# A change to a kernel

A Trainium2 kernel in raw Bass. Each change is traced through the code before it is run; then its result is given, and at the end why.

## The inputs

From the reference program:

~~~python
kernel_name = 'mk_dlrm_tower_d1_rec_r8_a422c8'
~~~

The reference program's inputs, by name, type and shape:

~~~text
r_dense_x: float32 [512, 128]
ids: int32 [512, 26]
tbl_0: float32 [125000, 128]
tbl_1: float32 [12500, 128]
tbl_2: float32 [12500, 128]
tbl_3: float32 [1250, 128]
tbl_4: float32 [1250, 128]
tbl_5: float32 [1000, 128]
tbl_6: float32 [1000, 128]
tbl_7: float32 [12500, 128]
tbl_8: float32 [12500, 128]
tbl_9: float32 [12500, 128]
tbl_10: float32 [12500, 128]
tbl_11: float32 [1000, 128]
tbl_12: float32 [1000, 128]
tbl_13: float32 [12500, 128]
tbl_14: float32 [1250, 128]
tbl_15: float32 [1250, 128]
tbl_16: float32 [1000, 128]
tbl_17: float32 [1000, 128]
tbl_18: float32 [1000, 128]
tbl_19: float32 [1000, 128]
tbl_20: float32 [1250, 128]
tbl_21: float32 [12500, 128]
tbl_22: float32 [1250, 128]
tbl_23: float32 [1250, 128]
tbl_24: float32 [1250, 128]
tbl_25: float32 [1250, 128]
W_top1: float32 [479, 512]
b_top1: float32 [512]
W_top2: float32 [512, 256]
b_top2: float32 [256]
W_top3: float32 [256, 1]
~~~

## The kernel

This version passes the check below.

~~~python
import numpy as np
import concourse.bass as bass
from concourse import mybir
from contextlib import ExitStack
B = 512
D = 128
F = 26
NF = F + 1
PAIRS = NF * (NF - 1) // 2
H1, H2 = 512, 256
P = 128
QP = 32
QUADS = P // QP
PICKED = [5, 6, 11, 12]
GATHERED = [f for f in range(F) if f not in PICKED]
VECTORS = GATHERED + [F] + PICKED
PICKED_ROWS = 1000
PICK_K = 8
PICK_P = PICKED_ROWS // PICK_K
TILE_B = 128
TURNS = B // TILE_B
UNIT_B = 64
UNITS = TILE_B // UNIT_B
FPG = P // UNIT_B
GATHERS = len(GATHERED) // FPG
SLOTS = UNITS * GATHERS
GPT = 4
TPT = -(-GATHERS // GPT)
TILES = UNITS * TPT
ET_BANKS = 3
HX = 1 + len(PICKED)
CLASS_B = UNIT_B // QUADS
GW = 28
JB = GW // QUADS
N1 = H1 // P
N2 = H2 // P
LAST = TURNS - 1
def interaction_kernel(nc, x, ids, base, picked_ids, picked_row, picked_tables, table, w1z, w1x, b1, w2, b2, w3, out):
    fp32 = mybir.dt.float32
    bf16 = mybir.dt.bfloat16
    fp16 = mybir.dt.float16
    i32 = mybir.dt.int32
    ALU = mybir.AluOpType
    ACT = mybir.ActivationFunctionType
    ctx = ExitStack()
    with ctx:
        def sb(name, shape, dt=fp32):
            return ctx.enter_context(nc.sbuf_tensor(name, shape, dt))
        def pb(name, shape):
            return ctx.enter_context(nc.psum_tensor(name, shape, fp32))
        def sem(name):
            return ctx.enter_context(nc.semaphore(name))
        ids_sb = sb("ids_sb", [P, TURNS * SLOTS], i32)
        base_sb = sb("base_sb", [P, GATHERS], i32)
        idx_all = sb("idx_all", [P, (TURNS + 1) * SLOTS], i32)
        idx_now = sb("idx_now", [P, UNITS, GATHERS], i32)
        rows = sb("rows", [P, SLOTS, D])
        pid_i = sb("pid_i", [PICK_P, len(PICKED) * B], i32)
        pid = sb("pid", [PICK_P, len(PICKED) * B], fp16)
        prow = sb("prow", [PICK_P, PICK_K])
        tab = [sb(f"tab{k}", [PICK_P, PICK_K, D]) for k in range(len(PICKED))]
        res = [sb(f"res{k}", [PICK_P, PICK_K, D]) for k in range(2)]
        low = [sb(f"low{k}", [PICK_P, PICK_K, D], bf16) for k in range(2)]
        onehot = [sb(f"onehot{k}", [PICK_P, PICK_K, B], bf16) for k in range(2)]
        x_rows = sb("x_rows", [P, B // P, D])
        hx = sb("hx", [P, HX, B])
        ident = sb("ident", [P, P])
        ct = sb("ct", [P, UNITS, UNIT_B, QP])
        z = sb("z", [P, JB, TILE_B])
        w1z_sb = sb("w1z_sb", [P, JB, H1])
        w1x_sb = sb("w1x_sb", [D, H1])
        w2_sb = sb("w2_sb", [P, N1, H2])
        w3_sb = sb("w3_sb", [P, N2])
        b1_sb = sb("b1_sb", [P, N1])
        b2_sb = sb("b2_sb", [P, N2])
        h1 = sb("h1", [P, N1, TILE_B])
        h2 = sb("h2", [P, N2, TILE_B])
        y_sb = sb("y_sb", [1, TILE_B + B])
        p_et = [pb(f"p_et{k}", [P, 512]) for k in range(ET_BANKS)]
        p_gram = [pb(f"p_gram{u}", [P, CLASS_B, GW]) for u in range(UNITS)]
        p_mlp = [pb(f"p_mlp{k}", [P, 4, TILE_B]) for k in range(3)]
        p_h1 = [p_mlp[n * 2 // N1][:, n % (N1 // 2), :] for n in range(N1)]
        p_h2 = [p_mlp[2][:, 0, :], p_mlp[0][:, 2, :]]
        p_y = p_mlp[2][0:1, 1, :]
        s_ids = sem("s_ids")
        s_pid = sem("s_pid")
        s_tab = [sem(f"s_tab{k}") for k in range(len(PICKED))]
        s_x = sem("s_x")
        s_w = sem("s_w")
        s_idx_all = sem("s_idx_all")
        s_idx = [sem(f"s_idx{u}") for u in range(UNITS)]
        s_units = sem("s_units")
        s_row = [sem(f"s_row{g}") for g in range(SLOTS)]
        s_ident = sem("s_ident")
        s_zero = sem("s_zero")
        s_pid16 = sem("s_pid16")
        s_res = sem("s_res")
        s_low = sem("s_low")
        s_onehot = sem("s_onehot")
        s_picked = sem("s_picked")
        s_xp = sem("s_xp")
        s_hx = sem("s_hx")
        s_et = [sem(f"s_et{t}") for t in range(TILES)]
        s_ct = [sem(f"s_ct{t}") for t in range(TILES)]
        s_cx = [sem(f"s_cx{u}") for u in range(UNITS)]
        s_gram = [sem(f"s_gram{u}") for u in range(UNITS)]
        s_z_dve = [sem(f"s_z_dve{u}") for u in range(UNITS)]
        s_z_act = [sem(f"s_z_act{u}") for u in range(UNITS)]
        s_h1p = [sem(f"s_h1p{k}") for k in range(2)]
        s_h1_dve = sem("s_h1_dve")
        s_h1_act = sem("s_h1_act")
        s_h2p = sem("s_h2p")
        s_h2_dve = sem("s_h2_dve")
        s_h2_act = sem("s_h2_act")
        s_yp = sem("s_yp")
        s_y = sem("s_y")
        s_out = sem("s_out")
        block = ctx.enter_context(nc.Block())
        def done(i):
            return i + 2
        def y_done(m):
            return m + 3
        def gathers_of(t):
            return range(t * GPT, min((t + 1) * GPT, GATHERS))
        def samples_of(m):
            if isinstance(m, int) and m >= LAST:
                return slice((m - LAST) * UNIT_B, (m - LAST + 1) * UNIT_B)
            return slice(0, TILE_B)
        def copy_tiles(engine, copy, mine, i, u):
            engine.wait_ge(s_gram[u], done(i - 1))
            for t in range(TPT):
                tile = u * TPT + t
                if tile % 2 != mine:
                    continue
                engine.wait_ge(s_et[tile], done(i))
                f0, n = t * GPT * FPG, FPG * len(gathers_of(t))
                src = p_et[tile % ET_BANKS][:, 0:n * UNIT_B].rearrange("p (f s) -> p s f", s=UNIT_B)
                copy(ct[:, u, :, f0:f0 + n], src).then_inc(s_ct[tile], 1)
        def copy_z(engine, copy, i, u, classes, finished):
            engine.wait_ge(s_gram[u], done(i))
            engine.wait_ge(s_h1p[0], done(i - 1))
            for s in classes:
                for j in range(QUADS):
                    b0 = u * UNIT_B + s * CLASS_B
                    last = copy(z[QP * j:QP * (j + 1), :, b0:b0 + CLASS_B],
                                p_gram[u][QP * s:QP * (s + 1), :, JB * j:JB * (j + 1)].rearrange("p b g -> p g b"))
            last.then_inc(finished[u], 1)
        @block.sync
        def _(sp):
            sp.dma_start(ids_sb[:], ids).then_inc(s_ids, 16)
            sp.dma_start(pid_i[:], picked_ids.broadcast_to([PICK_P, len(PICKED) * B])).then_inc(s_pid, 16)
            for k in range(0, len(PICKED)):
                sp.dma_start(tab[k][:], picked_tables[k]).then_inc(s_tab[k], 16)
            sp.dma_start(w1z_sb[:], w1z).then_inc(s_w, 16)
            sp.dma_start(w2_sb[:], w2).then_inc(s_w, 16)
            sp.wait_ge(s_y, y_done(LAST + 1))
            sp.dma_start(out, y_sb[:, TILE_B:]).then_inc(s_out, 16)
            sp.wait_ge(s_out, 16)
        @block.gpsimd
        def _(pool):
            nc.gpsimd.memset(ident[:], 0.0).then_inc(s_ident, 1)
            pool.wait_ge(s_ident, 1)
            nc.gpsimd.affine_select(out=ident[:], in_=ident[:], compare_op=ALU.not_equal, fill=1.0, base=0,
                                    pattern=[[-1, P]], channel_multiplier=1).then_inc(s_ident, 1)
            with pool.Fori(0, TURNS) as i:
                for u in range(UNITS):
                    pool.wait_ge(s_idx[u], i + 1)
                    pool.sem_inc(s_units, 1)
                    for g in range(GATHERS):
                        slot = u * GATHERS + g
                        pool.indirect_dma_start(
                            out=rows[:, slot, :], out_offset=None, in_=table,
                            in_offset=bass.IndirectOffsetOnAxis(ap=idx_now[:, u, g:g + 1], axis=0),
                        ).then_inc(s_row[slot], 16)
        @block.vector
        def _(dve):
            nc.vector.memset(idx_all[:, TURNS * SLOTS:], 0).then_inc(s_idx_all, 1)
            dve.wait_ge(s_ids, 32)
            nc.vector.tensor_tensor(
                idx_all[:, 0:TURNS * SLOTS].rearrange("p (v g) -> p v g", g=GATHERS),
                ids_sb[:].rearrange("p (v g) -> p v g", g=GATHERS),
                base_sb[:].rearrange("p (a g) -> p a g", a=1).broadcast_to([P, TURNS * UNITS, GATHERS]),
                ALU.add).then_inc(s_idx_all, 1)
            dve.wait_ge(s_idx_all, 2)
            for u in range(UNITS):
                nc.vector.tensor_copy(idx_now[:, u, :], idx_all[:, u * GATHERS:(u + 1) * GATHERS]).then_inc(s_idx[u], 1)
            for s in [*s_ct[0::2], *s_z_dve, s_y]:
                dve.sem_inc(s, 1)
            nc.vector.memset(h1[:], 0.0).then_inc(s_h1_dve, 1)
            nc.vector.memset(ct[:], 0.0).then_inc(s_zero, 1)
            for k in range(len(PICKED)):
                if k >= 2:
                    dve.wait_ge(s_picked, k - 1)
                dve.wait_ge(s_tab[k], 16)
                top = tab[k][:].bitcast(bf16).rearrange("p k (d h) -> p k d h", h=2)[:, :, :, 1]
                mid = res[k % 2][:].bitcast(bf16).rearrange("p k (d h) -> p k d h", h=2)[:, :, :, 1]
                nc.vector.tensor_tensor(res[k % 2][:], tab[k][:], top, ALU.subtract).then_inc(s_res, 1)
                if k == 0:
                    dve.wait_ge(s_pid16, 1)
                for c in range(PICK_K):
                    nc.vector.tensor_scalar(onehot[k % 2][:, c, :], pid[:, k * B:(k + 1) * B], prow[:, c:c + 1], None,
                                            ALU.is_equal).then_inc(s_onehot, 1)
                    if c == 0:
                        dve.wait_ge(s_res, k + 1)
                        nc.vector.tensor_tensor(low[k % 2][:], res[k % 2][:], mid, ALU.subtract).then_inc(s_low, 1)
            def relu_h1(m):
                c = samples_of(m)
                dve.wait_ge(s_h2p, done(m - 1))
                dve.wait_ge(s_h1p[0], done(m))
                for n in range(N1 // 2):
                    last = nc.vector.tensor_scalar(h1[:, n, c], p_h1[n][:, c], b1_sb[:, n:n + 1], 0.0, ALU.add, ALU.max)
                last.then_inc(s_h1_dve, 1)
            def relu_h2(m):
                c = samples_of(m)
                dve.wait_ge(s_yp, y_done(m - 1))
                dve.wait_ge(s_h2p, done(m))
                nc.vector.tensor_scalar(h2[:, 0, c], p_h2[0][:, c], b2_sb[:, 0:1], 0.0, ALU.add,
                                        ALU.max).then_inc(s_h2_dve, 1)
            def copy_y(m, at, n):
                dve.wait_ge(s_yp, y_done(m))
                nc.vector.tensor_copy(y_sb[0:1, at], p_y[:, samples_of(m)]).then_inc(s_y, 1)
            def unit(i, u, more):
                copy_tiles(dve, nc.vector.tensor_copy, 0, i, u)
                if more:
                    for t in range(TPT):
                        dve.wait_ge(s_et[u * TPT + t], done(i))
                    nc.vector.tensor_copy(idx_now[:, u, :], idx_all[:, bass.ds((i + 1) * SLOTS + u * GATHERS, GATHERS)])\
                        .then_inc(s_idx[u], 1)
                copy_z(dve, nc.vector.tensor_copy, i, u, range(0, QUADS, 2), s_z_dve)
            dve.wait_ge(s_zero, 1)
            dve.wait_ge(s_w, 16 * 6)
            with dve.Fori(0, LAST) as i:
                for u in range(UNITS):
                    unit(i, u, True)
                relu_h2(i - 1)
                relu_h1(i)
                copy_y(i - 1, bass.ds(i * TILE_B, TILE_B), TILE_B)
            unit(LAST, 0, False)
            relu_h2(LAST - 1)
            relu_h1(LAST)
            copy_y(LAST - 1, slice(LAST * TILE_B, TURNS * TILE_B), TILE_B)
            relu_h2(LAST)
            copy_y(LAST, slice(TURNS * TILE_B, TURNS * TILE_B + UNIT_B), UNIT_B)
            unit(LAST, 1, False)
            relu_h1(LAST + 1)
            relu_h2(LAST + 1)
            copy_y(LAST + 1, slice(TURNS * TILE_B + UNIT_B, (TURNS + 1) * TILE_B), UNIT_B)
        @block.scalar
        def _(act):
            act.dma_start(base_sb[:], base).then_inc(s_ids, 16)
            act.dma_start(prow[:], picked_row).then_inc(s_pid, 16)
            act.dma_start(x_rows[:], x).then_inc(s_x, 16)
            act.dma_start(w1x_sb[:], w1x).then_inc(s_w, 16)
            act.dma_start(w3_sb[:], w3).then_inc(s_w, 16)
            act.dma_start(b1_sb[:], b1).then_inc(s_w, 16)
            act.dma_start(b2_sb[:], b2).then_inc(s_w, 16)
            for s in [*s_ct[1::2], *s_cx, *s_z_act, s_h1_act]:
                act.sem_inc(s, 1)
            act.wait_ge(s_pid, 32)
            nc.scalar.copy(pid[:], pid_i[:]).then_inc(s_pid16, 1)
            act.wait_ge(s_xp, 1)
            nc.scalar.copy(hx[:, 0, :], p_mlp[2][:].rearrange("p n b -> p (n b)")).then_inc(s_hx, 1)
            for k in range(len(PICKED)):
                act.wait_ge(s_picked, k + 1)
                nc.scalar.copy(hx[:, 1 + k, :], p_et[k % ET_BANKS][:]).then_inc(s_hx, 1)
            def relu_h1(m):
                c = samples_of(m)
                act.wait_ge(s_h2p, done(m - 1))
                act.wait_ge(s_h1p[1], done(m))
                for n in range(N1 // 2, N1):
                    last = nc.scalar.activation(h1[:, n, c], p_h1[n][:, c], ACT.Relu, bias=b1_sb[:, n:n + 1])
                last.then_inc(s_h1_act, 1)
            def relu_h2(m):
                c = samples_of(m)
                act.wait_ge(s_yp, y_done(m - 1))
                act.wait_ge(s_h2p, done(m))
                nc.scalar.activation(h2[:, 1, c], p_h2[1][:, c], ACT.Relu, bias=b2_sb[:, 1:2]).then_inc(s_h2_act, 1)
            def unit(i, u):
                act.wait_ge(s_gram[u], done(i - 1))
                nc.scalar.copy(ct[:, u, :, len(GATHERED):NF],
                               hx[:, :, bass.ds(i * TILE_B + u * UNIT_B, UNIT_B)].rearrange("p v s -> p s v"))\
                    .then_inc(s_cx[u], 1)
                copy_tiles(act, nc.scalar.copy, 1, i, u)
                copy_z(act, nc.scalar.copy, i, u, range(1, QUADS, 2), s_z_act)
            act.wait_ge(s_zero, 1)
            act.wait_ge(s_hx, HX)
            act.wait_ge(s_w, 16 * 6)
            with act.Fori(0, LAST) as i:
                for u in range(UNITS):
                    unit(i, u)
                relu_h2(i - 1)
                relu_h1(i)
            unit(LAST, 0)
            relu_h2(LAST - 1)
            relu_h1(LAST)
            relu_h2(LAST)
            unit(LAST, 1)
            relu_h1(LAST + 1)
            relu_h2(LAST + 1)
        @block.tensor
        def _(pe):
            for s in [*s_et, *s_gram, *s_h1p, s_yp]:
                pe.sem_inc(s, 1)
            pe.wait_ge(s_ident, 2)
            pe.wait_ge(s_x, 16)
            for t in range(B // P):
                last = nc.tensor.transpose(p_mlp[2][:, t, :], x_rows[:, t, :], ident[:])
            last.then_inc(s_xp, 1)
            for k in range(len(PICKED)):
                if k >= ET_BANKS:
                    pe.wait_ge(s_hx, 2 + k - ET_BANKS)
                top = tab[k][:].bitcast(bf16).rearrange("p k (d h) -> p k d h", h=2)[:, :, :, 1]
                mid = res[k % 2][:].bitcast(bf16).rearrange("p k (d h) -> p k d h", h=2)[:, :, :, 1]
                for c in range(PICK_K):
                    pe.wait_ge(s_onehot, k * PICK_K + c + 1)
                    for n, part in enumerate((top, mid, low[k % 2])):
                        if c == 0 and n == 1:
                            pe.wait_ge(s_res, k + 1)
                        if c == 0 and n == 2:
                            pe.wait_ge(s_low, k + 1)
                        last = nc.tensor.matmul(p_et[k % ET_BANKS][:], part[:, c, :], onehot[k % 2][:, c, :],
                                                start=(c == 0 and n == 0), stop=(c == PICK_K - 1 and n == 2))
                last.then_inc(s_picked, 1)
            def transposes(i, u):
                for t in range(TPT):
                    tile = u * TPT + t
                    before = (tile - ET_BANKS) % TILES
                    pe.wait_ge(s_ct[before], done(i) if before < tile else done(i - 1))
                    for k, g in enumerate(gathers_of(t)):
                        slot = u * GATHERS + g
                        pe.wait_ge(s_row[slot], 16 * (i + 1))
                        last = nc.tensor.transpose(p_et[tile % ET_BANKS][:, k * P:(k + 1) * P], rows[:, slot, :],
                                                   ident[:])
                    last.then_inc(s_et[tile], 1)
            def products(i, u):
                for t in range(TPT):
                    pe.wait_ge(s_ct[u * TPT + t], done(i))
                pe.wait_ge(s_cx[u], done(i))
                pe.wait_ge(s_z_dve[u], done(i - 1))
                pe.wait_ge(s_z_act[u], done(i - 1))
                for b in range(CLASS_B):
                    for s in range(QUADS):
                        v = ct[:, u, s * CLASS_B + b, :]
                        last = nc.tensor.matmul(p_gram[u][QP * s:QP * (s + 1), b, :], v, v[:, 0:GW],
                                                start=True, stop=True)
                last.then_inc(s_gram[u], 1)
            def layer1(m, units, x_at):
                c = samples_of(m)
                turn = LAST if isinstance(m, int) else m
                pe.wait_ge(s_h1_act, done(m - 1))
                for n in [*range(N1 // 2, N1), *range(N1 // 2)]:
                    if n == 0:
                        pe.wait_ge(s_h1_dve, done(m - 1))
                        pe.wait_ge(s_h2_act, done(m - 1))
                    nc.tensor.matmul(p_h1[n][:, c], w1x_sb[:, n * P:(n + 1) * P], hx[:, 0, x_at],
                                     start=True, stop=False)
                    if n == N1 // 2:
                        for u in units:
                            pe.wait_ge(s_z_dve[u], done(turn))
                            pe.wait_ge(s_z_act[u], done(turn))
                    for g in range(JB):
                        last = nc.tensor.matmul(p_h1[n][:, c], w1z_sb[:, g, n * P:(n + 1) * P], z[:, g, c],
                                                start=False, stop=(g == JB - 1))
                    if n == N1 - 1:
                        last.then_inc(s_h1p[1], 1)
                last.then_inc(s_h1p[0], 1)
            def layer2(m):
                c = samples_of(m)
                pe.wait_ge(s_y, y_done(m - 1))
                pe.wait_ge(s_h1_dve, done(m))
                pe.wait_ge(s_h1_act, done(m))
                for n in range(N2):
                    for k in range(N1):
                        last = nc.tensor.matmul(p_h2[n][:, c], w2_sb[:, k, n * P:(n + 1) * P], h1[:, k, c],
                                                start=(k == 0), stop=(k == N1 - 1))
                last.then_inc(s_h2p, 1)
            def layer3(m):
                c = samples_of(m)
                pe.wait_ge(s_h2_dve, done(m))
                pe.wait_ge(s_h2_act, done(m))
                for k in range(N2):
                    last = nc.tensor.matmul(p_y[:, c], w3_sb[:, k:k + 1], h2[:, k, c],
                                            start=(k == 0), stop=(k == N2 - 1))
                last.then_inc(s_yp, 1)
            pe.wait_ge(s_hx, HX)
            pe.wait_ge(s_w, 16 * 6)
            with pe.Fori(0, LAST) as i:
                for u in range(UNITS):
                    transposes(i, u)
                    products(i, u)
                layer2(i - 1)
                layer1(i, range(UNITS), bass.ds(i * TILE_B, TILE_B))
                layer3(i - 1)
            x_at = LAST * TILE_B
            transposes(LAST, 0)
            products(LAST, 0)
            layer2(LAST - 1)
            layer1(LAST, [0], slice(x_at, x_at + UNIT_B))
            layer3(LAST - 1)
            layer2(LAST)
            layer3(LAST)
            transposes(LAST, 1)
            products(LAST, 1)
            layer1(LAST + 1, [1], slice(x_at + UNIT_B, x_at + TILE_B))
            layer2(LAST + 1)
            layer3(LAST + 1)
def kernel(**inputs):
    import concourse.bacc as bacc
    from concourse.bass_utils import run_bass_kernel_spmd
    a = {k: np.asarray(v) for k, v in inputs.items()}
    tables = [a[f"tbl_{f}"] for f in GATHERED]
    starts = np.cumsum([0] + [t.shape[0] for t in tables[:-1]])
    ids = a["ids"][:, GATHERED].reshape(B // UNIT_B, UNIT_B, GATHERS, FPG).transpose(3, 1, 0, 2)
    base = np.repeat(starts.reshape(GATHERS, FPG).T, UNIT_B, axis=0).astype(np.int32)
    low, high = np.triu_indices(NF, k=1)
    pair = np.full((NF, NF), PAIRS)
    pair[low, high] = pair[high, low] = np.arange(PAIRS)
    rows = np.full((QUADS, QP, JB), PAIRS)
    for f in range(NF):
        for g in range(f + 1, NF):
            rows[g // JB, f, g % JB] = pair[VECTORS[f], VECTORS[g]]
    w1 = a["W_top1"]
    padded = np.concatenate([w1[:PAIRS], np.zeros((1, H1), w1.dtype)])
    arrays = {
        "x": a["r_dense_x"].reshape(B // P, P, D).transpose(1, 0, 2),
        "ids": ids.reshape(P, TURNS * SLOTS),
        "base": base,
        "picked_ids": a["ids"][:, PICKED].T.reshape(1, -1),
        "picked_row": np.arange(PICKED_ROWS, dtype=np.float32).reshape(PICK_P, PICK_K),
        "picked_tables": np.stack([a[f"tbl_{f}"].reshape(PICK_P, PICK_K, D) for f in PICKED]),
        "table": np.concatenate(tables),
        "w1z": padded[rows.reshape(P, JB)],
        "w1x": w1[PAIRS:],
        "b1": a["b_top1"].reshape(N1, P).T,
        "w2": a["W_top2"].reshape(N1, P, H2).transpose(1, 0, 2),
        "b2": a["b_top2"].reshape(N2, P).T,
        "w3": a["W_top3"].reshape(N2, P).T,
    }
    arrays = {k: np.ascontiguousarray(v) for k, v in arrays.items()}
    nc = bacc.Bacc("TRN2", target_bir_lowering=False, num_devices=1)
    args = [nc.dram_tensor(k, v.shape, mybir.dt.from_np(v.dtype), kind="ExternalInput").ap() for k, v in arrays.items()]
    out = nc.dram_tensor("y", (1, B), mybir.dt.float32, kind="ExternalOutput").ap()
    interaction_kernel(nc, *args, out)
    r = run_bass_kernel_spmd(nc, [arrays], core_ids=[0])
    return r.results[0]["y"].reshape(B, 1)
~~~

## The check

Each version is built for the chip and then run in the instruction-level simulator with its race detector on. The run must end, and the outputs must be finite and agree with the reference within bounds. A version can fail by a data race, a semaphore race, a deadlock, NaN or inf, wrong values, a read of memory that it has not written, or a refusal by the build. The simulator fills memory that was never written with NaN and refuses most reads of bytes that still belong to an earlier tile. The race detector takes semaphore waits and drains, with what follows from them, as order. Queue order serves between TensorE's matmuls and transposes, except in the row-tile case below; on another engine it does not order a compute instruction's write after an earlier compute instruction's read, whatever the distance. It also counts as data races, when nothing orders them, two engines on one PSUM bank and 32-partition quadrant, reads included; two matmuls from different row tiles of one tiling mode into one bank and quadrant; and two Pool instructions in which different Q7 cores both read or both write the same 16 partitions, the cores being counted from each operand's start partition. A wait on an engine's compute instruction covers its earlier compute instructions. Most reads of SBUF or PSUM bytes last written under another tensor's name are refused, padding included.

## Change 1, to the kernel above

~~~diff
--- before.py
+++ after.py
@@ -27,8 +27,8 @@
 GPT = 4
 TPT = -(-GATHERS // GPT)
 TILES = UNITS * TPT
-ET_BANKS = 3
-HX = 1 + len(PICKED)
+ET_BANKS = 2
+HALF = len(PICKED) // 2
 CLASS_B = UNIT_B // QUADS
 GW = 28
 JB = GW // QUADS
@@ -55,15 +55,16 @@
         idx_all = sb("idx_all", [P, (TURNS + 1) * SLOTS], i32)
         idx_now = sb("idx_now", [P, UNITS, GATHERS], i32)
         rows = sb("rows", [P, SLOTS, D])
-        pid_i = sb("pid_i", [PICK_P, len(PICKED) * B], i32)
-        pid = sb("pid", [PICK_P, len(PICKED) * B], fp16)
+        pid_i = sb("pid_i", [PICK_P, TURNS, len(PICKED) * TILE_B], i32)
+        pid = sb("pid", [PICK_P, TURNS + 1, len(PICKED) * TILE_B], fp16)
         prow = sb("prow", [PICK_P, PICK_K])
         tab = [sb(f"tab{k}", [PICK_P, PICK_K, D]) for k in range(len(PICKED))]
-        res = [sb(f"res{k}", [PICK_P, PICK_K, D]) for k in range(2)]
-        low = [sb(f"low{k}", [PICK_P, PICK_K, D], bf16) for k in range(2)]
-        onehot = [sb(f"onehot{k}", [PICK_P, PICK_K, B], bf16) for k in range(2)]
+        res = [sb(f"res{k}", [PICK_P, PICK_K, D]) for k in range(len(PICKED))]
+        low = [sb(f"low{k}", [PICK_P, PICK_K, D], bf16) for k in range(len(PICKED))]
+        onehot = [sb(f"onehot{k}", [PICK_P, PICK_K, TILE_B], bf16) for k in range(len(PICKED))]
+        picked = sb("picked", [P, len(PICKED), TILE_B])
         x_rows = sb("x_rows", [P, B // P, D])
-        hx = sb("hx", [P, HX, B])
+        xt = sb("xt", [P, B])
         ident = sb("ident", [P, P])
         ct = sb("ct", [P, UNITS, UNIT_B, QP])
         z = sb("z", [P, JB, TILE_B])
@@ -75,15 +76,17 @@
         b2_sb = sb("b2_sb", [P, N2])
         h1 = sb("h1", [P, N1, TILE_B])
         h2 = sb("h2", [P, N2, TILE_B])
-        y_sb = sb("y_sb", [1, TILE_B + B])
+        y_sb = sb("y_sb", [1, B])
         p_et = [pb(f"p_et{k}", [P, 512]) for k in range(ET_BANKS)]
         p_gram = [pb(f"p_gram{u}", [P, CLASS_B, GW]) for u in range(UNITS)]
+        p_pick = pb("p_pick", [P, len(PICKED), TILE_B])
         p_mlp = [pb(f"p_mlp{k}", [P, 4, TILE_B]) for k in range(3)]
         p_h1 = [p_mlp[n * 2 // N1][:, n % (N1 // 2), :] for n in range(N1)]
         p_h2 = [p_mlp[2][:, 0, :], p_mlp[0][:, 2, :]]
         p_y = p_mlp[2][0:1, 1, :]
         s_ids = sem("s_ids")
-        s_pid = sem("s_pid")
+        s_prow = sem("s_prow")
+        s_pid = [sem(f"s_pid{t}") for t in range(TURNS)]
         s_tab = [sem(f"s_tab{k}") for k in range(len(PICKED))]
         s_x = sem("s_x")
         s_w = sem("s_w")
@@ -94,12 +97,13 @@
         s_ident = sem("s_ident")
         s_zero = sem("s_zero")
         s_pid16 = sem("s_pid16")
-        s_res = sem("s_res")
-        s_low = sem("s_low")
-        s_onehot = sem("s_onehot")
-        s_picked = sem("s_picked")
+        s_res = [sem(f"s_res{k}") for k in range(len(PICKED))]
+        s_low = [sem(f"s_low{k}") for k in range(len(PICKED))]
         s_xp = sem("s_xp")
-        s_hx = sem("s_hx")
+        s_xt = sem("s_xt")
+        s_onehot = [sem(f"s_onehot{k}") for k in range(len(PICKED))]
+        s_picked = [sem(f"s_picked{k}") for k in range(len(PICKED))]
+        s_stage = [sem(f"s_stage{h}") for h in range(2)]
         s_et = [sem(f"s_et{t}") for t in range(TILES)]
         s_ct = [sem(f"s_ct{t}") for t in range(TILES)]
         s_cx = [sem(f"s_cx{u}") for u in range(UNITS)]
@@ -118,14 +122,16 @@
         block = ctx.enter_context(nc.Block())
         def done(i):
             return i + 2
-        def y_done(m):
-            return m + 3
         def gathers_of(t):
             return range(t * GPT, min((t + 1) * GPT, GATHERS))
         def samples_of(m):
             if isinstance(m, int) and m >= LAST:
                 return slice((m - LAST) * UNIT_B, (m - LAST + 1) * UNIT_B)
             return slice(0, TILE_B)
+        def top_half(t):
+            return t[:].bitcast(bf16).rearrange("p k (d h) -> p k d h", h=2)[:, :, :, 1]
+        def one_turn(t, i):
+            return t[:, i, :] if isinstance(i, int) else t[:, bass.ds(i, 1), :].rearrange("p a n -> p (a n)")
         def copy_tiles(engine, copy, mine, i, u):
             engine.wait_ge(s_gram[u], done(i - 1))
             for t in range(TPT):
@@ -148,13 +154,21 @@
         @block.sync
         def _(sp):
             sp.dma_start(ids_sb[:], ids).then_inc(s_ids, 16)
-            sp.dma_start(pid_i[:], picked_ids.broadcast_to([PICK_P, len(PICKED) * B])).then_inc(s_pid, 16)
-            for k in range(0, len(PICKED)):
+            for k in range(len(PICKED)):
                 sp.dma_start(tab[k][:], picked_tables[k]).then_inc(s_tab[k], 16)
+                if k == 0:
+                    sp.dma_start(x_rows[:], x).then_inc(s_x, 16)
+            for t in range(1, TURNS):
+                sp.dma_start(pid_i[:, t, :], picked_ids[t:t + 1, :].broadcast_to([PICK_P, len(PICKED) * TILE_B]))\
+                    .then_inc(s_pid[t], 16)
+            sp.dma_start(w1x_sb[:], w1x).then_inc(s_w, 16)
             sp.dma_start(w1z_sb[:], w1z).then_inc(s_w, 16)
             sp.dma_start(w2_sb[:], w2).then_inc(s_w, 16)
-            sp.wait_ge(s_y, y_done(LAST + 1))
-            sp.dma_start(out, y_sb[:, TILE_B:]).then_inc(s_out, 16)
+            sp.dma_start(w3_sb[:], w3).then_inc(s_w, 16)
+            sp.dma_start(b1_sb[:], b1).then_inc(s_w, 16)
+            sp.dma_start(b2_sb[:], b2).then_inc(s_w, 16)
+            sp.wait_ge(s_y, done(LAST + 1))
+            sp.dma_start(out, y_sb[:]).then_inc(s_out, 16)
             sp.wait_ge(s_out, 16)
         @block.gpsimd
         def _(pool):
@@ -184,25 +198,25 @@
             dve.wait_ge(s_idx_all, 2)
             for u in range(UNITS):
                 nc.vector.tensor_copy(idx_now[:, u, :], idx_all[:, u * GATHERS:(u + 1) * GATHERS]).then_inc(s_idx[u], 1)
-            for s in [*s_ct[0::2], *s_z_dve, s_y]:
+            nc.vector.memset(ct[:, :, :, NF:QP], 0.0).then_inc(s_zero, 1)
+            nc.vector.memset(pid[:, TURNS, :], 0.0).then_inc(s_zero, 1)
+            for s in [*s_ct[0::2], *s_z_dve, s_y, s_h1_dve, s_h2_dve]:
                 dve.sem_inc(s, 1)
-            nc.vector.memset(h1[:], 0.0).then_inc(s_h1_dve, 1)
-            nc.vector.memset(ct[:], 0.0).then_inc(s_zero, 1)
+            def one_hot(i, tables):
+                for k in tables:
+                    now = slice(k * TILE_B, (k + 1) * TILE_B)
+                    for c in range(PICK_K):
+                        last = nc.vector.tensor_scalar(onehot[k][:, c, :], one_turn(pid, i)[:, now], prow[:, c:c + 1],
+                                                       None, ALU.is_equal)
+                    last.then_inc(s_onehot[k], 1)
+            dve.wait_ge(s_prow, 16)
+            dve.wait_ge(s_pid16, 1)
             for k in range(len(PICKED)):
-                if k >= 2:
-                    dve.wait_ge(s_picked, k - 1)
+                one_hot(0, [k])
                 dve.wait_ge(s_tab[k], 16)
-                top = tab[k][:].bitcast(bf16).rearrange("p k (d h) -> p k d h", h=2)[:, :, :, 1]
-                mid = res[k % 2][:].bitcast(bf16).rearrange("p k (d h) -> p k d h", h=2)[:, :, :, 1]
-                nc.vector.tensor_tensor(res[k % 2][:], tab[k][:], top, ALU.subtract).then_inc(s_res, 1)
-                if k == 0:
-                    dve.wait_ge(s_pid16, 1)
-                for c in range(PICK_K):
-                    nc.vector.tensor_scalar(onehot[k % 2][:, c, :], pid[:, k * B:(k + 1) * B], prow[:, c:c + 1], None,
-                                            ALU.is_equal).then_inc(s_onehot, 1)
-                    if c == 0:
-                        dve.wait_ge(s_res, k + 1)
-                        nc.vector.tensor_tensor(low[k % 2][:], res[k % 2][:], mid, ALU.subtract).then_inc(s_low, 1)
+                nc.vector.tensor_tensor(res[k][:], tab[k][:], top_half(tab[k]), ALU.subtract).then_inc(s_res[k], 1)
+                dve.wait_ge(s_res[k], 1)
+                nc.vector.tensor_tensor(low[k][:], res[k][:], top_half(res[k]), ALU.subtract).then_inc(s_low[k], 1)
             def relu_h1(m):
                 c = samples_of(m)
                 dve.wait_ge(s_h2p, done(m - 1))
@@ -212,57 +226,76 @@
                 last.then_inc(s_h1_dve, 1)
             def relu_h2(m):
                 c = samples_of(m)
-                dve.wait_ge(s_yp, y_done(m - 1))
+                dve.wait_ge(s_yp, done(m - 1))
                 dve.wait_ge(s_h2p, done(m))
                 nc.vector.tensor_scalar(h2[:, 0, c], p_h2[0][:, c], b2_sb[:, 0:1], 0.0, ALU.add,
                                         ALU.max).then_inc(s_h2_dve, 1)
-            def copy_y(m, at, n):
-                dve.wait_ge(s_yp, y_done(m))
+            def copy_y(m, at):
+                dve.wait_ge(s_yp, done(m))
                 nc.vector.tensor_copy(y_sb[0:1, at], p_y[:, samples_of(m)]).then_inc(s_y, 1)
-            def unit(i, u, more):
+            def tiles(i, u, more=True):
                 copy_tiles(dve, nc.vector.tensor_copy, 0, i, u)
                 if more:
                     for t in range(TPT):
                         dve.wait_ge(s_et[u * TPT + t], done(i))
                     nc.vector.tensor_copy(idx_now[:, u, :], idx_all[:, bass.ds((i + 1) * SLOTS + u * GATHERS, GATHERS)])\
                         .then_inc(s_idx[u], 1)
+            def products(i, u):
                 copy_z(dve, nc.vector.tensor_copy, i, u, range(0, QUADS, 2), s_z_dve)
-            dve.wait_ge(s_zero, 1)
+            def next_one_hot(i, tables):
+                for k in tables:
+                    dve.wait_ge(s_picked[k], i)
+                    one_hot(i, [k])
+            dve.wait_ge(s_zero, 2)
+            tiles(0, 0)
+            dve.wait_ge(s_pid16, TURNS)
+            next_one_hot(1, range(len(PICKED)))
             dve.wait_ge(s_w, 16 * 6)
             with dve.Fori(0, LAST) as i:
-                for u in range(UNITS):
-                    unit(i, u, True)
-                relu_h2(i - 1)
+                products(i, 0)
+                tiles(i, 1)
+                products(i, 1)
+                next_one_hot(i + 2, range(HALF))
                 relu_h1(i)
-                copy_y(i - 1, bass.ds(i * TILE_B, TILE_B), TILE_B)
-            unit(LAST, 0, False)
-            relu_h2(LAST - 1)
+                next_one_hot(i + 2, range(HALF, len(PICKED)))
+                relu_h2(i)
+                tiles(i + 1, 0)
+                copy_y(i, bass.ds(i * TILE_B, TILE_B))
+            products(LAST, 0)
             relu_h1(LAST)
-            copy_y(LAST - 1, slice(LAST * TILE_B, TURNS * TILE_B), TILE_B)
             relu_h2(LAST)
-            copy_y(LAST, slice(TURNS * TILE_B, TURNS * TILE_B + UNIT_B), UNIT_B)
-            unit(LAST, 1, False)
+            copy_y(LAST, slice(LAST * TILE_B, LAST * TILE_B + UNIT_B))
+            tiles(LAST, 1, more=False)
+            products(LAST, 1)
             relu_h1(LAST + 1)
             relu_h2(LAST + 1)
-            copy_y(LAST + 1, slice(TURNS * TILE_B + UNIT_B, (TURNS + 1) * TILE_B), UNIT_B)
+            copy_y(LAST + 1, slice(LAST * TILE_B + UNIT_B, TURNS * TILE_B))
         @block.scalar
         def _(act):
             act.dma_start(base_sb[:], base).then_inc(s_ids, 16)
-            act.dma_start(prow[:], picked_row).then_inc(s_pid, 16)
-            act.dma_start(x_rows[:], x).then_inc(s_x, 16)
-            act.dma_start(w1x_sb[:], w1x).then_inc(s_w, 16)
-            act.dma_start(w3_sb[:], w3).then_inc(s_w, 16)
-            act.dma_start(b1_sb[:], b1).then_inc(s_w, 16)
-            act.dma_start(b2_sb[:], b2).then_inc(s_w, 16)
-            for s in [*s_ct[1::2], *s_cx, *s_z_act, s_h1_act]:
+            act.dma_start(pid_i[:, 0, :], picked_ids[0:1, :].broadcast_to([PICK_P, len(PICKED) * TILE_B]))\
+                .then_inc(s_pid[0], 16)
+            act.dma_start(prow[:], picked_row).then_inc(s_prow, 16)
+            for s in [*s_ct[1::2], *s_cx, *s_z_act, s_h1_act, s_h2_act]:
                 act.sem_inc(s, 1)
-            act.wait_ge(s_pid, 32)
-            nc.scalar.copy(pid[:], pid_i[:]).then_inc(s_pid16, 1)
-            act.wait_ge(s_xp, 1)
-            nc.scalar.copy(hx[:, 0, :], p_mlp[2][:].rearrange("p n b -> p (n b)")).then_inc(s_hx, 1)
-            for k in range(len(PICKED)):
-                act.wait_ge(s_picked, k + 1)
-                nc.scalar.copy(hx[:, 1 + k, :], p_et[k % ET_BANKS][:]).then_inc(s_hx, 1)
+            def narrow_ids(i):
+                act.wait_ge(s_pid[i], 16)
+                nc.scalar.copy(pid[:, i, :], pid_i[:, i, :]).then_inc(s_pid16, 1)
+            def stage(i, h):
+                ks = slice(h * HALF, (h + 1) * HALF)
+                for k in range(h * HALF, (h + 1) * HALF):
+                    act.wait_ge(s_picked[k], i + 1)
+                for u in range(UNITS):
+                    act.wait_ge(s_cx[u], done(i - 1))
+                nc.scalar.copy(picked[:, ks, :], p_pick[:, ks, :]).then_inc(s_stage[h], 1)
+            def columns(i, u):
+                act.wait_ge(s_gram[u], done(i - 1))
+                for h in range(2):
+                    act.wait_ge(s_stage[h], i + 1)
+                nc.scalar.copy(ct[:, u, :, len(GATHERED)], xt[:, bass.ds(i * TILE_B + u * UNIT_B, UNIT_B)])
+                nc.scalar.copy(ct[:, u, :, len(GATHERED) + 1:NF],
+                               picked[:, :, u * UNIT_B:(u + 1) * UNIT_B].rearrange("p v s -> p s v"))\
+                    .then_inc(s_cx[u], 1)
             def relu_h1(m):
                 c = samples_of(m)
                 act.wait_ge(s_h2p, done(m - 1))
@@ -272,55 +305,60 @@
                 last.then_inc(s_h1_act, 1)
             def relu_h2(m):
                 c = samples_of(m)
-                act.wait_ge(s_yp, y_done(m - 1))
+                act.wait_ge(s_yp, done(m - 1))
                 act.wait_ge(s_h2p, done(m))
                 nc.scalar.activation(h2[:, 1, c], p_h2[1][:, c], ACT.Relu, bias=b2_sb[:, 1:2]).then_inc(s_h2_act, 1)
-            def unit(i, u):
-                act.wait_ge(s_gram[u], done(i - 1))
-                nc.scalar.copy(ct[:, u, :, len(GATHERED):NF],
-                               hx[:, :, bass.ds(i * TILE_B + u * UNIT_B, UNIT_B)].rearrange("p v s -> p s v"))\
-                    .then_inc(s_cx[u], 1)
+            def tiles(i, u):
                 copy_tiles(act, nc.scalar.copy, 1, i, u)
+            def products(i, u):
                 copy_z(act, nc.scalar.copy, i, u, range(1, QUADS, 2), s_z_act)
-            act.wait_ge(s_zero, 1)
-            act.wait_ge(s_hx, HX)
+            narrow_ids(0)
+            act.wait_ge(s_xp, 1)
+            nc.scalar.copy(xt[:], p_mlp[2][:].rearrange("p n b -> p (n b)")).then_inc(s_xt, 1)
+            for t in range(1, TURNS):
+                narrow_ids(t)
+            act.wait_ge(s_zero, 2)
+            act.wait_ge(s_xt, 1)
+            stage(0, 0)
+            stage(0, 1)
+            for u in range(UNITS):
+                columns(0, u)
+            tiles(0, 0)
             act.wait_ge(s_w, 16 * 6)
             with act.Fori(0, LAST) as i:
+                products(i, 0)
+                stage(i + 1, 0)
+                tiles(i, 1)
+                products(i, 1)
+                stage(i + 1, 1)
                 for u in range(UNITS):
-                    unit(i, u)
-                relu_h2(i - 1)
+                    columns(i + 1, u)
                 relu_h1(i)
-            unit(LAST, 0)
-            relu_h2(LAST - 1)
+                relu_h2(i)
+                tiles(i + 1, 0)
+            products(LAST, 0)
             relu_h1(LAST)
             relu_h2(LAST)
-            unit(LAST, 1)
+            tiles(LAST, 1)
+            products(LAST, 1)
             relu_h1(LAST + 1)
             relu_h2(LAST + 1)
         @block.tensor
         def _(pe):
-            for s in [*s_et, *s_gram, *s_h1p, s_yp]:
+            for s in [*s_et, *s_gram, *s_h1p, s_h2p, s_yp]:
                 pe.sem_inc(s, 1)
-            pe.wait_ge(s_ident, 2)
-            pe.wait_ge(s_x, 16)
-            for t in range(B // P):
-                last = nc.tensor.transpose(p_mlp[2][:, t, :], x_rows[:, t, :], ident[:])
-            last.then_inc(s_xp, 1)
-            for k in range(len(PICKED)):
-                if k >= ET_BANKS:
-                    pe.wait_ge(s_hx, 2 + k - ET_BANKS)
-                top = tab[k][:].bitcast(bf16).rearrange("p k (d h) -> p k d h", h=2)[:, :, :, 1]
-                mid = res[k % 2][:].bitcast(bf16).rearrange("p k (d h) -> p k d h", h=2)[:, :, :, 1]
-                for c in range(PICK_K):
-                    pe.wait_ge(s_onehot, k * PICK_K + c + 1)
-                    for n, part in enumerate((top, mid, low[k % 2])):
-                        if c == 0 and n == 1:
-                            pe.wait_ge(s_res, k + 1)
-                        if c == 0 and n == 2:
-                            pe.wait_ge(s_low, k + 1)
-                        last = nc.tensor.matmul(p_et[k % ET_BANKS][:], part[:, c, :], onehot[k % 2][:, c, :],
-                                                start=(c == 0 and n == 0), stop=(c == PICK_K - 1 and n == 2))
-                last.then_inc(s_picked, 1)
+            def pick(i, tables):
+                for k in tables:
+                    if not isinstance(i, int):
+                        pe.wait_ge(s_stage[k // HALF], i)
+                    pe.wait_ge(s_onehot[k], i + 1)
+                    for n, part in enumerate((top_half(tab[k]), top_half(res[k]), low[k])):
+                        if isinstance(i, int):
+                            pe.wait_ge((s_tab[k], s_res[k], s_low[k])[n], (16, 1, 1)[n])
+                        for c in range(PICK_K):
+                            last = nc.tensor.matmul(p_pick[:, k, :], part[:, c, :], onehot[k][:, c, :],
+                                                    start=(n == 0 and c == 0), stop=(n == 2 and c == PICK_K - 1))
+                    last.then_inc(s_picked[k], 1)
             def transposes(i, u):
                 for t in range(TPT):
                     tile = u * TPT + t
@@ -352,7 +390,7 @@
                     if n == 0:
                         pe.wait_ge(s_h1_dve, done(m - 1))
                         pe.wait_ge(s_h2_act, done(m - 1))
-                    nc.tensor.matmul(p_h1[n][:, c], w1x_sb[:, n * P:(n + 1) * P], hx[:, 0, x_at],
+                    nc.tensor.matmul(p_h1[n][:, c], w1x_sb[:, n * P:(n + 1) * P], xt[:, x_at],
                                      start=True, stop=False)
                     if n == N1 // 2:
                         for u in units:
@@ -366,7 +404,7 @@
                 last.then_inc(s_h1p[0], 1)
             def layer2(m):
                 c = samples_of(m)
-                pe.wait_ge(s_y, y_done(m - 1))
+                pe.wait_ge(s_y, done(m - 1))
                 pe.wait_ge(s_h1_dve, done(m))
                 pe.wait_ge(s_h1_act, done(m))
                 for n in range(N2):
@@ -382,21 +420,28 @@
                     last = nc.tensor.matmul(p_y[:, c], w3_sb[:, k:k + 1], h2[:, k, c],
                                             start=(k == 0), stop=(k == N2 - 1))
                 last.then_inc(s_yp, 1)
-            pe.wait_ge(s_hx, HX)
+            pe.wait_ge(s_ident, 2)
+            pe.wait_ge(s_x, 16)
+            for t in range(B // P):
+                last = nc.tensor.transpose(p_mlp[2][:, t, :], x_rows[:, t, :], ident[:])
+            last.then_inc(s_xp, 1)
+            pick(0, range(len(PICKED)))
+            transposes(0, 0)
+            pe.wait_ge(s_xt, 1)
             pe.wait_ge(s_w, 16 * 6)
             with pe.Fori(0, LAST) as i:
-                for u in range(UNITS):
-                    transposes(i, u)
-                    products(i, u)
-                layer2(i - 1)
+                products(i, 0)
+                pick(i + 1, range(HALF))
+                transposes(i, 1)
+                products(i, 1)
+                pick(i + 1, range(HALF, len(PICKED)))
                 layer1(i, range(UNITS), bass.ds(i * TILE_B, TILE_B))
-                layer3(i - 1)
+                layer2(i)
+                transposes(i + 1, 0)
+                layer3(i)
             x_at = LAST * TILE_B
-            transposes(LAST, 0)
             products(LAST, 0)
-            layer2(LAST - 1)
             layer1(LAST, [0], slice(x_at, x_at + UNIT_B))
-            layer3(LAST - 1)
             layer2(LAST)
             layer3(LAST)
             transposes(LAST, 1)
@@ -425,7 +470,7 @@
         "x": a["r_dense_x"].reshape(B // P, P, D).transpose(1, 0, 2),
         "ids": ids.reshape(P, TURNS * SLOTS),
         "base": base,
-        "picked_ids": a["ids"][:, PICKED].T.reshape(1, -1),
+        "picked_ids": a["ids"][:, PICKED].reshape(TURNS, TILE_B, len(PICKED)).transpose(0, 2, 1).reshape(TURNS, -1),
         "picked_row": np.arange(PICKED_ROWS, dtype=np.float32).reshape(PICK_P, PICK_K),
         "picked_tables": np.stack([a[f"tbl_{f}"].reshape(PICK_P, PICK_K, D) for f in PICKED]),
         "table": np.concatenate(tables),
~~~

### Trace

1. The hunks in order.
 - Constants: ET_BANKS 3 to 2, HALF = 2, HX removed.
 - SBUF: pid_i, pid split per turn (pid has TURNS+1 = 5 slots); res, low, onehot get four copies each; onehot is 128 samples wide; picked and xt replace hx; y_sb is [1, 512].
 - PSUM: p_et 2, p_gram 2, p_pick 1, p_mlp 3.
 - Semaphores: s_prow, s_pid per turn, s_res/s_low/s_onehot/s_picked per table, s_stage per half, s_xt.
 - Queues: loads move from ACT to SP; the one-hot work is pipelined two turns ahead, the pick matmuls and staging one turn ahead; layers 2 and 3 now run in the same turn; host picked_ids becomes [4, 512].

2. Space. PSUM: 2+2+1+3 = 8 banks; p_gram is 16*28*4 = 1792 bytes, and p_pick is 4*128*4 = 2048, one bank. SBUF per partition: rows 22*512 = 11264; tab 16384, res 16384, low 8192, onehot 4*8*128*2 = 8192, pid_i 8192, pid 5*512*2 = 5120, picked 2048, x_rows 2048, xt 2048, ct 2*64*32*4 = 16384, z 7*128*4 = 3584, w1z 14336, w2 4096, others small. About 125 KB, well inside.

3. Semaphore starts. s_h2p now has pe.sem_inc, s_h2_dve and s_h2_act get one, and s_h1_dve gets sem_inc in place of the memset increment. With done(m) = m+2, `layer1(0)` waits done(-1) = 1 on s_h1_act, s_h1_dve, s_h2_act: met. relu_h1(0) waits s_h2p >= 1: the increment. s_y starts 1; layer2(0) waits done(-1) = 1. copy_y(0) waits s_yp >= 2, after layer3(0). All five phases (0..4) count once each. SP waits s_y >= done(4) = 6: 1+5 = 6. Consistent.
 The removed h1 memset only served layer2(-1), which is gone.

4. ct coverage. `memset(ct[:, :, :, NF:QP])` zeroes columns 27..31. Columns 0..21 come from tile copies, 22 from xt, 23..26 from picked. len(GATHERED) = 22, so 22+1:27 is four. Matmul v reads all 32, so every column is written before use. Is products waiting on s_zero? Products wait s_ct, from DVE and ACT; ACT waits s_zero 2 before its copies, and DVE's tiles follow its own wait. s_cx comes after it too. Ordered.

5. SUSPECT: `columns` has two ACT copies, only the second incrementing s_cx. A wait on an engine's compute instruction covers its earlier compute instructions, so column 22 is covered. They write different columns.

6. PSUM bank of p_pick: could PE write while ACT reads? ACT `stage(i+1, 0)` reads tables 0,1 of the bank after waiting s_picked[0], s_picked[1] >= i+2. PE in turn i: pick(i+1, 0..1), transposes(i,1), products(i,1), then pick(i+1, 2..3). Between these, what makes the second pick wait for ACT's read of half 0? In `pick`, `pe.wait_ge(s_stage[k // HALF], i)` with argument i+1: for k = 2,3 it waits s_stage[1] >= i+1, the previous turn's half 1. That is not stage(i+1,0), which takes s_stage[0] to i+2.
 Is there an indirect chain? PE's products(i,1) waits for s_ct[u*TPT+t] of tiles u=1. ACT order: products(i,0), stage(i+1,0), tiles(i,1). TPT = ceil(11/4) = 3, TILES = 6; unit 1 tiles are 3,4,5, with odd 3 and 5 on ACT. Products(i,1) on PE waits s_ct[3] >= done(i), incremented by ACT after stage(i+1,0). A wait on an ACT compute instruction covers its earlier compute instructions, so the read of half 0 ends before the pick of half 1. Closed by `pe.wait_ge(s_ct[u * TPT + t], done(i))`.

7. The reverse: ACT stage(i+1,1) waits s_picked[2], [3] >= i+2. PE's next write to p_pick is pick(i+2, 0..1) in the next trip, after products(i+1,0); it waits s_stage[0] >= i+2, and also products(i+1,0) waits s_cx[0] >= done(i+1). columns(i+1,0) follows stage(i+1,1) on ACT, so that read is covered. In the prologue stage(0,0) needs s_picked[0], [1] >= 1. PE pick(0, range(4)) writes all four tables with no s_stage wait, because i is an int. Table 1's `last.then_inc(s_picked[1])` lets ACT begin stage(0,0) reading p_pick[:, 0:2, :] over the bank while PE issues table 2 and 3 matmuls into the same bank, quadrants 0..3.
 Does any line hold ACT back? stage(0,0) waits s_picked[0..1] >= 1 and s_cx[u] >= done(-1) = 1, the initial increments. Before it on ACT: narrow_ids 0..3, s_xp 1, s_zero 2, s_xt 1. s_zero comes from DVE's memsets ahead of the one-hots; narrow_ids(t) waits DMA s_pid[t]; s_xp comes from PE's last x transpose, ahead of the picks; s_xt is ACT's own. None depends on s_picked[3].
 Is PE delayed past it? PE's pick for k = 2 waits s_onehot[2], s_tab[2], s_res[2], s_low[2], all from DVE and SP. None depends on ACT's stage read. So PE writes to the bank for tables 2,3 and the ACT read of half 0 are unordered.

8. Could the matmul order hide this? Output rows are all 128 partitions (D = 128) of one bank. The check counts "two engines on one PSUM bank and 32-partition quadrant, reads included" as a race, and the Trainium skill's PSUM page says disjoint columns of a bank still collide. Columns 0..255 against 256..511 are in one 2 KiB bank of `pb("p_pick", [P, 4, 128])`. So the finding stands for the prologue.

9. Remaining places. start=True of table 1 clears has_written bits over the bank, but each table's group finishes before the next starts, so values hold. In p_mlp the x transposes fill bank 2; layer1 writes p_mlp[0] and [1], n=3 being p_mlp[1]; layer2(0) writes p_mlp[2] after waiting s_h1_act, behind the xt copy.
 onehot at the last trip: next_one_hot(i+2) with i = 2 gives turn 4, the zeroed pid slot; it waits s_picked >= 4, reached by pick(3), which is PE's pick(i+1) in that trip. Fine.

10. Transposes with two banks: `before = (tile - 2) % 6`, waiting s_ct of the tile two earlier. For tile 0 it is tile 4 at done(i-1); even tiles use bank 0 and DVE, odd bank 1 and ACT. Reuse is ordered. Does the loop cycle? PE pick(i+1,half 0) needs s_onehot >= i+2: for i = 0 from next_one_hot(1) before the loop, which needs s_picked >= 1. DVE's tiles(0,0) waits s_et[0], after pick(0): fine. DVE's next_one_hot(i+2, half 1) waits s_picked[2..3] >= i+2, from the same trip before layer1: no cycle.
 copy_z waits s_h1p[0] >= done(i-1): previous layer1. Fine.

11. Weighing: counts, coverage and deadlock close. The riskiest spot is the prologue, where stage(0,0) reads the p_pick bank with picks of tables 2 and 3 still writing it and no wait either way. Table 2's one-hots on DVE come after table 1's, so the ACT read and PE write fall near each other, and a detector based on semaphore order sees no edge whatever the timing. The forecast is a data race on PSUM.

Verdict before the run: it fails with a data race (chance of passing: 8 in 100).

### Result

The version failed with a data race.

~~~text
PsumBankConflict: PSUM bank conflict (core 0): PE WRITE(p_pick) and the earlier Activation READ(p_pick) both use PSUM bank 4, partitions 0-31, and nothing orders them: the earlier instruction is Activation instruction #9 and engine PE is only synchronized with Activation instructions through #4.
Prior Instruction I-481 : ACT TensorCopy wait:S[s_cx1]>=1 out=[dt.float32@picked_set:[[512, 128], [1, 256]]] in=[dt.float32@p_pick_set:[[512, 128], [1, 256]]]  update:S[s_stage0]++1
Current Instruction I-698 :  PE Matmult wait:S[s_tab2]>=16 out=[dt.float32@p_pick_set+256:[[512, 128], [1, 128]]] in=[dt.bfloat16@onehot2_set:[[1024, 125], [1, 128]], dt.bfloat16@tab2_set+1:[[2048, 125], [2, 128]]] start_tensor_calc=True stop_tensor_calc=False tile_size=(128, 128) tile_position=(0, 0) 
~~~

## Trying a fix

Step 7 found it: Activation #9 (I-481) is `stage(0, 0)`, reading 256 columns of `p_pick`; I-698 is table 2's pick at offset 256, same bank 4. PE is synchronized with Activation only through #4. The first staging must wait for table 3's pick.

~~~diff
--- before.py
+++ after.py
@@ -320,4 +320,5 @@
             act.wait_ge(s_zero, 2)
             act.wait_ge(s_xt, 1)
+            act.wait_ge(s_picked[len(PICKED) - 1], 1)
             stage(0, 0)
             stage(0, 1)
~~~

With `s_picked[3]` at 1, every prologue pick precedes the Activation read. The next PE write, `pick(1, ...)`, follows `products(0, 0)`, which waits on `s_cx[0]` behind both stagings. The picks need only DVE and loads already unblocked by `narrow_ids(0)`, so no cycle forms, and no count or space changes. Inside the loop, `s_ct[3]` and `s_cx[0]` separate the halves. The remaining risk is a fault later in the run that the stop hid. Chance of passing: 88 in 100.

The patched version passed the check.

The run confirms that ordering the first half's read behind the prologue's picks closes the conflict, and that the stop hid nothing else the check finds; the patched version was not run on a chip. It cures the fault, giving up `stage(0, 0)` before tables 2 and 3. "must wait for table 3's pick" is too strong: a PE wait on `s_stage[0]` before table 2's prologue pick would also order the pair. "The picks need only DVE and loads already unblocked by `narrow_ids(0)`" is too narrow: the loads do not wait on `narrow_ids(0)`, and on PE the picks also stand behind the x transposes, which wait on Pool's `s_ident` and the load of `x`. Neither of these waits on an Activation instruction, so still no cycle forms.

## Why change 1 failed

The deciding rule, in the check's text and the Trainium skill's PSUM page alike, counts bank and quadrant, not columns. The earlier kernel spread its four tables over three banks, `p_et[k % ET_BANKS]`, so that only table 3 reused one, behind a wait on `s_hx`.

A chip would be harmed if the two overlap in time: by that page a TensorE write beside a ScalarE read of one bank and quadrant raises `PSUM_COLLISION`, and the read mostly returns wrong data.

The trace in hindsight. Steps 7 and 8 decided it, and both hold: the prologue leaves the half-0 read and the later picks unordered, and disjoint columns of one bank still conflict. The loop's order, closed in step 6 through `s_ct` and in step 7 through `s_cx`, recounts correctly. The failing run stopped too early to test those closures; the patched version leaves the loop as it was and passed.

To carry over. When several accumulators share one PSUM bank and quadrant and another engine reads them out in parts, check that each later matmul into that bank and quadrant is ordered against the earlier part's read, above all in a peeled first turn that lacks the steps which give the order in the loop. Here `products(i, 1)` stands between the two halves' picks in the loop, and nothing stands between them in `pick(0, range(len(PICKED)))`. The wait that `isinstance(i, int)` skips would not have helped: for table 2 at turn 0 it asks `s_stage[1]` for 0, which is always met.
